# A change to a kernel

A Trainium2 kernel in raw Bass. Each change is traced through the code before it is run; then its result is given, and at the end why.

## The inputs

From the reference program:

~~~python
kernel_name = 'mk_adaln_d1_jaxref_r8_c929d4'
~~~

The reference program's inputs, by name, type and shape:

~~~text
L0_attn_x: float32 [16, 256, 128]
L0_attn_ln1_w: float32 [128]
L0_attn_Wq: float32 [128, 128]
L0_attn_Wk: float32 [128, 128]
L0_attn_Wv: float32 [128, 128]
L0_attn_rel_bias: float32 [32, 16]
L0_attn_scale: float32 [16]
L0_attn_Wo: float32 [128, 128]
L0_attn_ln2_w: float32 [128]
L0_attn_W1: float32 [128, 512]
L0_attn_W2: float32 [512, 128]
L0_ffn_gate_w: float32 [32, 128]
L0_ffn_w1: float32 [32, 128, 96]
L0_ffn_w3: float32 [32, 128, 96]
L0_ffn_w2: float32 [32, 96, 128]
L0_ffn_e_bias: float32 [32]
L0_c: float32 [16, 128]
L0_wmod: float32 [128, 768]
~~~

## The kernel

This version passes the check below. Parts that the changes do not touch are left out, as marked.

~~~python
from contextlib import ExitStack
import numpy as np
import concourse.bass as bass
from concourse import mybir
ALU = mybir.AluOpType
ACT = mybir.ActivationFunctionType
F32 = mybir.dt.float32
BF16 = mybir.dt.bfloat16
I32 = mybir.dt.int32
U32 = mybir.dt.uint32
AX_X = mybir.AxisListType.X
RMAX = bass.bass_isa.ReduceOp.max
P = 128
NB, SEQ, D = 16, 256, 128
TPB = SEQ // P
NT = NB * TPB
H, HD = 16, 8
HID = 512
NBUCKET, MAXDIST = 32, 128
NE, TOPK, INNER = 32, 4, 96
# ... lines 21 to 35 left out
GROUP = 4
NPAIR = NB // 2
S_A, S_B = 0, 2
# ... lines 39 to 50 left out
def build(nc, x, ln1_w, Wq, Wk, Wv, rel_bias, scale, Wo, ln2_w, W1, W2, gate_w, w1, w3, w2, e_bias, c, wmod,
          onehot, out):
    ctx = ExitStack()
    with ctx:
# ... lines 55 to 76 left out
        w2s = sb("w2s", [P, HID // P, D])
# ... lines 78 to 95 left out
        Y = sb("Y", [P, NT, D])
# ... lines 97 to 103 left out
        rstd = sb("rstd", [P, NT])
        st1 = sb("st1", [P, NT])
        st2 = sb("st2", [P, NT])
        XH = sb("XH", [P, TPB, D])
# ... lines 108 to 122 left out
        NARG = 2 * TPB * H + TPB
        arg = sb("arg", [P, NARG])
        rs = sb("rs", [P, NARG])
# ... lines 126 to 131 left out
        YT = sb("YT", [P, H // 4, SEQ])
# ... lines 133 to 136 left out
        YS = [YT[:, 2 * i + 1, :].rearrange("p (t d) -> p t d", t=TPB) for i in range(2)]
        hid = [sb(f"hid{i}", [P, HID // P, SEQ]) for i in range(2)]
        zt = XH
        hid_flat = [hid[i][:, :, :].rearrange("p c t -> p (c t)") for i in range(2)]
# ... lines 141 to 144 left out
        h2_flat = [QKT[:, i * TPB * TOPK * DW:(i + 1) * TPB * TOPK * DW] for i in range(GROUP)]
        ROWS = [f.rearrange("p (t k w) -> p t k w", t=TPB, k=TOPK) for f in h2_flat]
        H2 = [r[:, :, 0, 0:D] for r in ROWS]
# ... lines 148 to 153 left out
        OH = [sb(f"OH{i}", [P, TPB, TOPK, NE], BF16) for i in range(2)]
        OHT = sb("OHT", [P, TPB, TOPK, NE])
        rank = sb("rank", [P, TPB, NE])
        rk = sb("rk", [P, TPB * TOPK])
        wsum = sb("wsum", [P, TPB])
        posi = [sb(f"posi{i}", [P, TPB * TOPK], I32) for i in range(GROUP)]
        mean_g = sb("mean_g", [P, GROUP * TPB])
        rstd_g = sb("rstd_g", [P, GROUP * TPB])
        nmr_g = sb("nmr_g", [P, GROUP * TPB])
        var_g = sb("var_g", [P, GROUP * TPB])
        tg = [sb(f"tg{i}", [P, GROUP * TPB]) for i in range(3)]
        place_no = sb("place_no", [P, NT * TOPK])
# ... lines 166 to 185 left out
        aT = [hid[1][:, 0:2, :].rearrange("p a b -> p (a b)"), YT[:, 2:4, :].rearrange("p a b -> p (a b)")]
        yo = [hid[1][:, 2:4, :].rearrange("p a b -> p (a b)"), YT[:, 0:2, :].rearrange("p a b -> p (a b)")]
        yidx = [sb(f"yidx{i}", [P, XG], I32) for i in range(2)]
        tag = [sb(f"tag{i}", [P, XG, 2]) for i in range(4)]
        G = [f[:, i * TPB * TOPK * D:(i + 1) * TPB * TOPK * D].rearrange("p (t k d) -> p t k d", t=TPB, k=TOPK)
# ... lines 191 to 195 left out
        PS = ctx.enter_context(nc.psum_tensor("PS", [P, 8, 512], F32))
        names = """ld_c ld_wm ident_ready ld_x0 ld_x ld_w ld_v ld_b ld_e pool_c pool_s pool_n
            sc_act sc_dve sc_pe md_pe md_dve wr_mod ld_moda0 ld_moda ld_mod gt_pe gt_dve dr_pe dr_dve wr_dist
            rep_dist0 rep_dist1 rep_dist2 rep_dist3 ld_bias0 ld_bias1 ld_bias2 ld_bias3 bias0
            dve_s flag_ready hm_ready
            xh_ready h_scaled h_ready h_kept xt_done hT_ready qkv_done raw_done sq_done ss_ready rs_done v_ready
            qn_done qkt_done
# ... lines 203 to 212 stand in the diff
        def at(b, *batches):
            return isinstance(b, int) and b in batches
        def bank(b, n=512, m=0):
            return PS[:, b, m:m + n]
# ... lines 217 to 232 stand in the diff
            def __init__(self, eng, name, start=0, alone=False):
                self.eng, self.sem, self.n, self.at, self.alone = eng, s[name], start, 0, alone
            def __call__(self, ins):
# ... lines 236 to 238 left out
            def wait(self):
                self.eng.wait_ge(self.sem, self.at + self.n)
# ... lines 241 to 259 left out
        def mean_var(dve, step, n=NT, mean=mean, var=var, tmp=rstd, st1=st1, st2=st2):
# ... lines 261 to 269 left out
        def load_many(engine, table, at, top, n=8):
            return nc.values_load_multi_w_load_instructions(
                table[:, bass.ds(at, n)], engines=[engine], min_val=0, max_val=top,
                skip_runtime_bounds_check_because="every entry is clamped where the table is made")[1]
        def row_stats(dve, step, src):
            for n in range(NT):
                last = dve.bn_stats(stats[:, n, :], src[:, n, :])
            step(last)
        def tok(buf, b, t=0, n=1):
            return buf[:, bass.ds(b * TPB + t, n), :]
        def tok1(buf, b, t):
            return tok(buf, b, t).rearrange("p a d -> p (a d)")
        @block.sync
        def _(sp):
            sp.dma_start(csb[:, :], c).then_inc(s["ld_c"], 16)
            sp.dma_start(wm, wmod).then_inc(s["ld_wm"], 16)
            sp.dma_start(relb[:, :], rel_bias).then_inc(s["ld_b"], 16)
            sp.dma_start(oneh[:, :], onehot).then_inc(s["ld_b"], 16)
            sp.dma_start(scol[:, :], scale.rearrange("(h a) -> h a", a=1)).then_inc(s["ld_b"], 16)
            sp.dma_start(srep[:, :], scale.rearrange("(h a b) -> h a b", a=1, b=1).to_broadcast([H, HD, 1])
                         ).then_inc(s["ld_b"], 16)
            for dst, src in ((wqkv[:, 0:D], Wq), (wqkv[:, D:2 * D], Wk), (wqkv[:, 2 * D:], Wv),
                             (ln1[:, :], ln1_w.rearrange("(p a) -> p a", a=1)), (gate[:, :], gate_w)):
                sp.dma_start(dst, src).then_inc(s["ld_w"], 16)
            sp.wait_ge(s["md_dve"], 1)
            sp.dma_start(mod_rows, mrow[:, :, :].rearrange("b m d -> b (m d)")).then_inc(s["wr_mod"], 16)
            sp.wait_ge(s["dr_dve"], 2)
            sp.dma_start(dist_row, drow[:, :]).then_inc(s["wr_dist"], 16)
            sp.wait_ge(s["wr_mod"], 16)
            def rows_of_mod(first, n):
                return bass.AP(mod_rows.tensor, first * 6 * D, [[0, P], [6 * D, n], [1, 2 * D]])
            sp.dma_start(moda[:, 0:4, :, :].rearrange("p b m d -> p b (m d)"), rows_of_mod(0, 4)).then_inc(s["ld_moda0"], 16)
            sp.wait_ge(s["wr_dist"], 16)
            def replicate(j):
                sp.dma_start(dist_rep[j::QH, :, :].rearrange("h p l -> p h l"),
                             bass.AP(dist_row.tensor, j * RL, [[0, P], [QH * RL, QH], [1, RL]])
                             ).then_inc(s[f"rep_dist{j}"], 16)
            def skew(j):
                sp.wait_ge(s[f"rep_dist{j}"], 16)
                heads = BIAS[:, 2 * j:2 * j + 2, :].rearrange("p u (i w) -> p (u i) w", w=HW)
                for first, w in ((0, SEQ), (SEQ, P)):
                    src = bass.AP(dist_rep.tensor, j * P * RL + P, [[RL - 1, P], [QH * P * RL, QH], [1, w]])
                    sp.dma_start(heads[:, :, first:first + w], src).then_inc(s[f"ld_bias{j}"], 16)
# ... lines 313 to 318 left out
            sp.dma_start(moda[:, 4:NB, :, :].rearrange("p b m d -> p b (m d)"), rows_of_mod(4, NB - 4)
# ... lines 320 to 322 left out
            for dst, src in (*((wo[g * QH * HD:(g + 1) * QH * HD, :], Wo.rearrange("(c g d) n -> g c d n", c=QH, g=QH)[g])
                               for g in range(QH)),
                             (w1s[:, :], W1), (w2s[:, :, :], W2.rearrange("(c p) d -> p c d", p=P)),
# ... lines 326 to 328 left out
                sp.dma_start(dst, src).then_inc(s["ld_v"], 16)
            sp.wait_ge(s["zero_ready"], 1)
            sp.dma_start(bass.AP(xs.tensor, 0, [[DW, P], [REGION * DW, NE + 1], [1, DW]]),
                         pad_row[:, :].unsqueeze(1).to_broadcast([P, NE + 1, DW])).then_inc(s["zero_done"], 16)
            sp.wait_ge(s["h_ready"], NB)
            sp.dma_start(modb[:, :, :, :].rearrange("p b m d -> p b (m d)"),
                         bass.AP(mod_rows.tensor, 2 * D, [[0, P], [6 * D, NB], [1, 4 * D]])).then_inc(s["ld_mod"], 16)
            sp.wait_ge(s["l_ready"], NB * UNITS + 2)
            w13v = w13.rearrange("p (e g i) -> p e g i", e=NE, g=2)
            sp.dma_start(w13v[:, :, 0, :], w1.rearrange("e d i -> d e i")).then_inc(s["ld_e"], 16)
            sp.dma_start(w13v[:, :, 1, :], w3.rearrange("e d i -> d e i")).then_inc(s["ld_e"], 16)
            sp.wait_ge(s["t_ready"], 1)
            rows_of = treg[0:1, 2:4, :].rearrange("p a b -> p (a b)")
            def rows_at(i):
                return load_many(mybir.EngineType.SP, rows_of, i * XG, DUMMY)
            def load_pair(rows, buf):
                for j in range(2 * XG):
# ... lines 346 to 353 stand in the diff
                i = four * 4
                for pair in range(2):
                    rows = rows_at(i + 2 * pair + 4)
                    sp.wait_ge(s["xt_ev"], i + 2 * pair + 2 + 2)
                    load_pair(rows, 2 * pair)
            for par in range(2):
                sp.wait_ge(s[f"yst{par}"], 16 * XG * XSTEPS // 2)
            ysv = ys[0:YROWS, :].rearrange("(b p t k) d -> b p (t k d)", b=NB, t=TPB, p=P)
            for b in range(NB):
                r = b % len(G)
                if b >= len(G):
                    sp.wait_ge(s[f"g_free{r}"], 1)
                sp.dma_start(G[r].rearrange("p t k d -> p (t k d)"), ysv[b]).then_inc(s[f"g_rows{r}"], 16)
        @block.gpsimd
        def _(pool):
# ... lines 369 to 387 left out
            pool.iota(place_no[:, :], [[P * TPB * TOPK, NB], [1, TPB * TOPK]], base=0, channel_multiplier=TPB * TOPK,
# ... lines 389 to 402 left out
            def scale_h(b, par):
                pool.wait_ge(s["xh_ready"], b + 1)
                settle(pool)
                pool.tensor_tensor(HB[par][:, :, :], XH[:, :, :], moda[:, bass.ds(b, 1), 1, :].to_broadcast([P, TPB, D]),
                                   ALU.mult).then_inc(s["h_scaled"], 1)
            def shift_h(b, par):
                pool.wait_ge(s["h_scaled"], b + 1)
                settle(pool)
                pool.tensor_tensor(HB[par][:, :, :], HB[par][:, :, :],
                                   moda[:, bass.ds(b, 1), 0, :].to_broadcast([P, TPB, D]), ALU.add).then_inc(s["h_ready"], 1)
            def keep_h(b, par):
                pool.wait_ge(s["h_ready"], b + 1)
                settle(pool)
                pool.tensor_copy(tok(Y, b, 0, TPB), HB[par][:, :, :]).then_inc(s["h_kept"], 1)
            def h_rows(b, par):
                if b >= 2:
                    pool.wait_ge(s["hT_ready"], b - 1)
# ... lines 420 to 423 left out
            def squares(b, par):
                pool.wait_ge(s["raw_done"], b + 1)
# ... lines 426 to 429 left out
            def norms(b, hb=None, par=None):
                step = Steps(pool, "pool_n", alone=True)
                step.at = (b - 1) * STEPS_N
# ... lines 433 to 440 left out
                step(pool.tensor_scalar(rs[:, :].bitcast(I32), arg[:, :].bitcast(I32), -0.5, float(0x5f3759df),
                                        ALU.mult, ALU.add))
                for i in range(3):
                    step.wait()
                    step(pool.tensor_tensor(nt1[:, :], rs[:, :], rs[:, :], ALU.mult))
# ... lines 446 to 456 left out
                    last = step(pool.tensor_tensor(rs[:, :], rs[:, :], nt1[:, :], ALU.mult))
                step.wait()
                pool.sem_inc(s["rs_done"], 1)
                assert step.n == STEPS_N, step.n
            def values(b, par):
                pool.wait_ge(s["rs_done"], b + 1)
                if not at(b, 0):
                    pool.wait_ge(s["pv_done"], (b - 1) * 4 + 2)
                settle(pool)
                for t in range(TPB):
                    last = pool.tensor_scalar(V[par][:, t, :, 0:HD].rearrange("p (g c) d -> p c g d", c=QH),
                                              RAW[par][:, t, 2 * D:3 * D].rearrange("p (c g d) -> p c g d", c=QH, g=QH),
                                              rs[:, nqk + t:nqk + t + 1], None, ALU.mult)
# ... lines 470 to 476 left out
            def sequence(b, par, left=NB):
# ... lines 478 to 481 left out
                if left >= 2:
                    squares(b + 2, par)
                    if left >= 4:
                        pool.wait_ge(s["hT_ready"], b + 3)
# ... lines 486 to 498 left out
            pool.wait_ge(s["hT_ready"], 2)
# ... lines 500 to 506 left out
            with pool.Fori(0, 5) as two:
                b = two * 2 + 1
                sequence(b, 1)
# ... lines 510 to 516 stand in the diff
                    pool.wait_ge(s["h2_copies"], b + 1)
                    settle(pool)
                    for t in range(TPB):
                        for k in range(TOPK):
# ... lines 521 to 534 stand in the diff
                settle(pool)
                for j in range(XG):
                    pool.indirect_dma_start(
                        out=ys, out_offset=bass.IndirectOffsetOnAxis(ap=yidx[par][:, j:j + 1], axis=0),
                        in_=yo[par][:, j * P:(j + 1) * P], in_offset=None).then_inc(s[f"yst{par}"], 16)
            with pool.Fori(0, XSTEPS // 2) as two:
# ... lines 541 to 543 left out
        def _(act):
            xv = x.rearrange("b (t p) d -> p (b t) d", p=P)
            act.dma_start(X[:, 0:8, :], xv[:, 0:8, :]).then_inc(s["ld_x0"], 16)
            act.sem_inc(s["exp_done"], 2)
# ... lines 548 to 551 left out
            def make_hT(b, par):
                act.wait_ge(s["xt_done"], b + 1)
                if not at(b, 0, 1):
                    act.wait_ge(s["qkv_done"], b - 1)
# ... lines 556 to 558 left out
                last.then_inc(s["hT_ready"], 1)
            def raw(b, par):
                act.wait_ge(s["qkv_done"], b + 1)
                act.activation(RAW[par][:, :, :], PS[:, PRE:PRE + TPB, 0:3 * D], ACT.Copy).then_inc(s["raw_done"], 1)
            def qk_heads(b, par):
# ... lines 564 to 568 left out
                last.then_inc(s["qkt_act"], 1)
# ... lines 570 to 574 left out
            def context(b, half):
                act.wait_ge(s["pv_done"], b * 4 + 2 * half + 2 + 2)
                if half == 0 and not at(b, 0):
# ... lines 578 to 585 left out
            def sequence(b, par, first=False, left=NB):
                exp(b, 0)
                exp(b, 1)
                if not first:
# ... lines 590 to 599 left out
                if not first:
# ... lines 601 to 614 left out
            sequence(0, 0, first=True)
            with act.Fori(0, 5) as two:
# ... lines 617 to 619 left out
            for left in range(4, -1, -1):
                sequence(NB - 1 - left, left % 2 ^ 1, left=left)
            context(NB - 1, 1)
            yn_T(NB - 1)
# ... lines 624 to 630 stand in the diff
                act.activation(mT[n % 2], bank(0, SEQ), ACT.Copy).then_inc(s["m_tev"], 1)
            def relu(b, n):
# ... lines 633 to 641 stand in the diff
                                          scale=rstd_g[:, c_:c_ + 1])
                last.then_inc(s["xn_ready"], 1)
            def routed(b, n):
                act.wait_ge(s["r_t"], b + 1)
                act.activation(H2T[n % 2], bank(4, SEQ), ACT.Copy).then_inc(s["r_tev"], 1)
# ... lines 647 to 675 stand in the diff
                act.wait_ge(s["a_dve"], i + 1)
                act.activation(sg[par].rearrange("p (a b i) -> p a b i", a=2, b=2),
                               PS[:, 2 + 2 * par:4 + 2 * par, 0:4 * INNER]
                               .rearrange("p a (b g i) -> p a b g i", b=2, g=2)[:, :, :, 0, :],
# ... lines 680 to 684 left out
            act.sem_inc(s["at_act"], 2)
# ... lines 686 to 690 left out
            with act.Fori(0, XSTEPS // 4 - 1) as four:
                for n in range(4):
                    step(four * 4 + n, n % 2)
# ... lines 694 to 696 left out
            for b in range(NB):
                act.wait_ge(s["acc_ready"], b + 1)
# ... lines 699 to 702 left out
        def _(pe):
            pe.sem_inc(s["pv_done"], 2)
# ... lines 705 to 716 left out
            def h_T(b, par):
                pe.wait_ge(s["h_ready"], b + 1)
                if not at(b, 0):
                    pe.wait_ge(s["hT_ready"], b)
                if not at(b, 0, 1, 2):
                    pe.wait_ge(s["yt_ready"], 2 * (b - 3) + 1)
# ... lines 723 to 738 stand in the diff
                for qk in range(2):
                    for t in range(TPB):
                        last = pe.transpose(bank(PRE, P, qk * SEQ + t * P), QKN[:, (qk * TPB + t) * P:(qk * TPB + t + 1) * P],
                                            ident[:, :])
# ... lines 743 to 746 left out
            def pair(b, par, j):
                if j == 0:
                    pe.wait_ge(s["qkt_act"], b + 1)
                if j == 2:
                    pe.wait_ge(s["qkt_dve"], b + 1)
                pe.wait_ge(s["l_ready"], b * UNITS + 2 * j + 2)
                for quad in range(QH):
                    r = slice(quad * QH * HD, (quad + 1) * QH * HD)
                    pe.matmul(bank(S_A + quad, SEQ), KT[par][r, 0:P], QM[par][r, j, :], start=True, stop=True)
                for quad in range(QH):
                    r = slice(quad * QH * HD, (quad + 1) * QH * HD)
                    last = pe.matmul(bank(S_A + quad, P, SEQ), KT[par][r, P:SEQ], QM[par][r, j, P:SEQ],
                                     start=True, stop=True)
                    if quad == 1:
                        last.then_inc(s["qk_done"], 1)
                last.then_inc(s["qk_done"], 1)
            def products(b, par, g, h_done=None):
                pe.wait_ge(s["exp_done"], b * UNITS + 2 * g + 2 + 2)
                if g == 0:
                    pe.wait_ge(s["v_ready"], b + 1)
                    pe.wait_ge(s["hT_ready"], h_done)
                    if not at(b, 0):
                        pe.wait_ge(s["yt_ready"], 2 * b - 1)
                if g == 2 and not at(b, 0):
                    pe.wait_ge(s["y_ready"], b)
# ... lines 772 to 783 left out
            def ctx_T(b, heads=None):
                pe.wait_ge(s["yt_ready"], 2 * b + 2)
                if heads is not None:
                    pe.wait_ge(s["qkt_act"], heads)
                    pe.wait_ge(s["qkt_dve"], heads)
# ... lines 789 to 800 left out
                    last = pe.matmul(bank(CTX + 1, P, SEQ + t * P), YNT[:, t * P:(t + 1) * P], wo[:, :], start=True, stop=True)
                last.then_inc(s["o5_done"], 1)
            def sequence(b, par, first=False, left=NB):
# ... lines 804 to 810 stand in the diff
                    qk_T(b + 1, b + 3 if left >= 2 else NB)
                pair(b, par, 2)
                products(b, par, 1)
                if not first:
                    ctx_T(b - 1, b + 2 if left >= 1 else NB)
                pair(b, par, 3)
                if not first:
                    yn_T(b - 1)
                if left >= 3:
# ... lines 820 to 825 stand in the diff
            h_T(0, 0)
            qkv(0, 0)
            h_T(1, 1)
            qkv(1, 1)
            h_T(2, 0)
            qk_T(0, 2)
            pair(0, 0, 0)
            sequence(0, 0, first=True)
            pe.wait_ge(s["ld_v"], 16 * 9)
            with pe.Fori(0, 5) as two:
# ... lines 836 to 840 left out
            products(NB - 1, 1, 3)
# ... lines 842 to 846 left out
            def m_transposes(b, n):
                pe.wait_ge(s["ys_staged"], b + 1)
                for t in range(TPB):
                    last = pe.transpose(bank(0, P, t * P), YS[n % 2][:, t, :], ident[:, :])
                last.then_inc(s["m_t"], 1)
            def hidden(b, n):
                pe.wait_ge(s["m_tev"], b + 1)
                for ch in range(HID // P):
                    last = pe.matmul(bank(1 + ch // 2, SEQ, (ch % 2) * SEQ), w1s[:, ch * P:(ch + 1) * P],
                                     mT[n % 2], start=True, stop=True)
# ... lines 857 to 866 stand in the diff
                pe.wait_ge(s["h2_ready"], b + 1)
                for t in range(TPB):
                    last = pe.transpose(bank(4, P, t * P), H2[n][:, t, :], ident[:, :])
                last.then_inc(s["r_t"], 1)
                pe.wait_ge(s["r_tev"], b + 1)
                for t in range(TPB):
                    last = pe.matmul(bank(5, NE, t * NE), H2T[n % 2][:, t * P:(t + 1) * P], gateT[:, :],
                                     start=True, stop=True)
                last.then_inc(s["r_lg"], 1)
            def count(at, left, right, start=False):
                for k in range(TOPK):
                    last = pe.matmul(bank(6, NE, at * NE), left[:, :], right[:, k, :], start=start and k == 0, stop=True,
# ... lines 879 to 883 left out
            def ranks(b, n):
                pe.wait_ge(s["r_mask"], b + 1)
                if not at(b, 0):
                    all_before(n + 1)
                    count(1, rest, OH[(n + 1) % 2][:, 1, :, :])
# ... lines 889 to 915 stand in the diff
            pe.wait_ge(s["tv_ready"], 1)
            for j in range(4):
                last = pe.matmul(PS[0:1, 1, j * P:(j + 1) * P], tv[:, j:j + 1], ident[:, :], start=True, stop=True)
# ... lines 919 to 927 left out
            def rows_T(i, buf, turn):
                pe.wait_ge(s[f"x_rows{buf}"], 16 * XG * (turn + 1))
# ... lines 930 to 932 left out
            def gate_up(i, par, experts):
# ... lines 934 to 936 left out
                for j, e in enumerate(experts):
                    last = pe.matmul(bank(2 + 2 * par + j // 2, 2 * INNER, (j % 2) * 2 * INNER),
                                     xgT[par][:, j * P:(j + 1) * P], w13[:, bass.ds(e * (2 * INNER), 2 * INNER)],
# ... lines 940 to 947 left out
            def down(i, par, experts):
# ... lines 949 to 951 left out
                for j, e in enumerate(experts):
                    last = pe.matmul(bank(6 + par, P, j * P), aT[par][0:INNER, j * P:(j + 1) * P], w2f[:, bass.ds(e * D, D)],
                                     start=True, stop=True)
                last.then_inc(s["y_pe"], 1)
            pe.sem_inc(s["y_pe"], 2)
            def experts(i, n):
                return load_many(mybir.EngineType.PE, e_of, i * XG, NE - 1, n * XG)
            def eight_steps(i, turn, now=None, ahead=None, left=XSTEPS):
                first = now is not None
                if first:
# ... lines 962 to 966 left out
                for n in range(8):
# ... lines 968 to 970 left out
                    if left >= n + 2:
                        rows_T(m + 2, (n + 2) % 4, turn + (n + 2) // 4)
                    a_T(m, par)
                    if not first or n > 0:
# ... lines 975 to 983 left out
            with pe.Fori(1, XSTEPS // 8 - 1) as eight:
# ... lines 985 to 990 left out
            for b in range(NB):
                if summed_on_pe(b):
                    r = b % len(G)
                    pe.wait_ge(s[f"g_rows{r}"], 16 * (b // len(G) + 1))
                    if n >= 4:
                        pe.wait_ge(s["acc_s"], n - 4 + 1)
                    for k in range(TOPK):
                        last = pe.matmul(bank(n % 4, SEQ), ident[:, :], G[r][:, :, k, :], start=(k == 0), stop=(k == TOPK - 1))
                    last.then_inc(s["ks_pe"], 1)
                    if b + len(G) < NB:
                        pe.wait_ge(s["ks_pe"], n + 1)
                        pe.sem_inc(s[f"g_free{r}"], 1)
                    n += 1
        @block.vector
        def _(dve):
            st = Steps(dve, "dve_s")
            dve.sem_inc(s["l_ready"], 2)
            dve.sem_inc(s["z_done"], 1)
            dve.sem_inc(s["xt_ev"], 2)
            dve.sem_inc(s["a_dve"], 2)
            dve.sem_inc(s["y_ev"], 2)
# ... lines 1012 to 1053 left out
            def q_heads(b, par):
                dve.wait_ge(s["qkt_done"], 2 * b + 2)
                dve.tensor_tensor(QM[par][:, 2:QH, 0:SEQ - 1],
                                  bank(PRE + 1, SEQ - 1, 1).unsqueeze(1).to_broadcast([P, QH - 2, SEQ - 1]),
                                  hmask[:, 2:QH].unsqueeze(2).to_broadcast([P, QH - 2, SEQ - 1]), ALU.mult
                                  ).then_inc(s["qkt_dve"], 1)
            def add(b, u):
# ... lines 1061 to 1063 left out
                at = S_A if u % 2 == 0 else S_B
# ... lines 1065 to 1085 left out
            def y_rows(b):
                dve.wait_ge(s["o5_done"], b + 1)
                dve.wait_ge(s["h_kept"], b + 1)
                dve.tensor_tensor(tok(Y, b, 0, TPB), bank(CTX + 1, SEQ, SEQ).rearrange("p (t d) -> p t d", t=TPB),
                                  tok(Y, b, 0, TPB), ALU.add).then_inc(s["y_ready"], 1)
                dve.wait_ge(s["y_ready"], b + 1)
# ... lines 1092 to 1168 left out
            dve.sem_inc(s["hm_ready"], 1)
# ... lines 1170 to 1189 left out
            layer_stats(8, NT - 8)
# ... lines 1191 to 1198 left out
            rsqrt(dve, st, rs[:, :], arg[:, :], nt1[:, :], nt2[:, :])
            st.wait()
            dve.sem_inc(s["rs_done"], 1)
# ... lines 1202 to 1204 left out
            layer_roots(8, NT - 8)
# ... lines 1206 to 1209 left out
            sequence(0, 0, first=True)
            dve.wait_ge(s["ld_v"], 16 * 9)
            dve.tensor_scalar(w1s[:, :], w1s[:, :], ln2[:, 0:1], None, ALU.mult).then_inc(s["w1_scaled"], 1)
            with dve.Fori(0, 5) as two:
# ... lines 1214 to 1220 left out
            dve.wait_ge(s["y_ready"], NB)
# ... lines 1222 to 1227 left out
            rsqrt(dve, st, rstd[:, :], var[:, :], st1[:, :], st2[:, :])
            st.wait()
            dve.wait_ge(s["ld_mod"], 16)
            STEPS_M, STEPS_R, STEPS_G = 4, 11, 17
            def mlp_out(b, n, j):
                step = Steps(dve, "m_s")
# ... lines 1234 to 1241 stand in the diff
                                       ALU.mult))
                step.wait()
                step(dve.tensor_tensor(tok(X, b, 0, TPB), tok(X, b, 0, TPB), zt[:, :, :], ALU.add))
                step.wait()
                settle(dve)
                for t in range(TPB):
                    step(dve.bn_stats(stats[:, j * TPB + t, :], tok1(X, b, t)))
                step.wait()
                assert step.n == STEPS_M, step.n
            def group_stats(g, n):
                step = Steps(dve, "rg_s")
                step.at = g * STEPS_G
# ... lines 1254 to 1259 left out
                dve.scalar_tensor_tensor(nmr_g[:, 0:n], mean_g[:, 0:n], -1.0, rstd_g[:, 0:n], ALU.mult, ALU.mult
                                         ).then_inc(s["ln_ready"], 1)
                assert step.n == STEPS_G, step.n
            def modulated(b, n):
                step = Steps(dve, "h_s")
                step.at = b
                dve.wait_ge(s["xn_ready"], b + 1)
                step(dve.tensor_tensor(H2[n], H2[n], modb[:, bass.ds(b, 1), 2, :].to_broadcast([P, TPB, D]), ALU.mult))
                step.wait()
                dve.tensor_tensor(H2[n], H2[n], modb[:, bass.ds(b, 1), 1, :].to_broadcast([P, TPB, D]),
                                  ALU.add).then_inc(s["h2_ready"], 1)
            ids = nt1[:, 0:TPB * TOPK]
            oht = OHT[:, :, :, :].rearrange("p t k e -> p (t k) e")
            def pick(b, j):
                step = Steps(dve, "rt_s")
                step.at = b * STEPS_R
                dve.wait_ge(s["r_th"], b + 1)
                step(dve.tensor_scalar(score[:, :, :], th[j % 2][:, :, :], 0.5, 0.5, ALU.mult, ALU.add))
                step.wait()
                step(dve.tensor_tensor(sel[:, :, :], score[:, :, :], ebias[:, :].unsqueeze(1).to_broadcast([P, TPB, NE]), ALU.add))
                step.wait()
                settle(dve)
                for t in range(TPB):
                    last = dve.max(top[:, t, :], sel[:, t, :])
                step(last)
                step.wait()
                settle(dve)
                for t in range(TPB):
                    last = dve.max_index(topi[:, t, :], top[:, t, :], sel[:, t, :])
                step(last)
                step.wait()
                step(dve.tensor_copy(ids.rearrange("p (t k) -> p t k", t=TPB), topi[:, :, 0:TOPK]))
                step.wait()
                dve.tensor_tensor(OH[j % 2][:, :, :, :].rearrange("p t k e -> p (t k) e"),
                                  iota_e[:, :].unsqueeze(1).to_broadcast([P, TPB * TOPK, NE]),
                                  ids.unsqueeze(2).to_broadcast([P, TPB * TOPK, NE]), ALU.is_equal
                                  ).then_inc(s["r_mask"], 1)
                dve.wait_ge(s["r_mask"], b + 1)
                step(dve.tensor_tensor(OHT[:, :, :, :], OH[j % 2][:, :, :, :],
                                       score[:, :, :].unsqueeze(2).to_broadcast([P, TPB, TOPK, NE]), ALU.mult))
                step.wait()
                step(dve.tensor_reduce(rk[:, :], oht, AX_X, ALU.add))
                step.wait()
                step(dve.tensor_reduce(wsum[:, :], rk[:, :].rearrange("p (t k) -> p t k", t=TPB), AX_X, ALU.add))
                step.wait()
                step(dve.reciprocal(wsum[:, :], wsum[:, :]))
                step.wait()
                dve.tensor_tensor(ROWS[j][:, :, :, D],
                                  rk[:, :].rearrange("p (t k) -> p t k", t=TPB),
                                  wsum[:, :].unsqueeze(2).to_broadcast([P, TPB, TOPK]), ALU.mult)
                assert step.n == STEPS_R - 2, step.n
            def place(b, j):
                step = Steps(dve, "rt_s", start=STEPS_R - 2)
                step.at = b * STEPS_R
                dve.wait_ge(s["r_rank"], b + 1)
                step(dve.tensor_tensor(OHT[:, :, :, :], OH[j % 2][:, :, :, :],
                                       bank(6, TPB * NE).rearrange("p (t e) -> p t e", t=TPB).unsqueeze(2)
                                       .to_broadcast([P, TPB, TOPK, NE]), ALU.mult))
                step.wait()
                step(dve.tensor_reduce(rk[:, :], oht, AX_X, ALU.add))
                step.wait()
# ... lines 1321 to 1344 stand in the diff
            st.wait()
            st(dve.tensor_scalar(over[:, :], cnt[:, :], -float(P), 0.0, ALU.add, ALU.max))
            st(dve.tensor_scalar(cnti[:, :], cnt[:, :], float(P - 1), None, ALU.add))
# ... lines 1348 to 1386 left out
            def rows_ev(i, par, buf, first=False):
                dve.wait_ge(s["xt_pe"], i + 1)
                if not first:
                    dve.wait_ge(s["y_ev"], i - 4 + 1 + 2)
                dve.tensor_copy(tag[buf][:, :, 0], xg[buf][:, :, D])
                dve.tensor_tensor(tag[buf][:, :, 1], xg[buf][:, :, D + 1], slot_no[:, bass.ds(i * XG, XG)], ALU.min)
# ... lines 1393 to 1400 left out
            def y_evac(i, par, buf, turns=None):
# ... lines 1402 to 1407 left out
                dve.tensor_tensor(yidx[par][:, :], tag[buf][:, :, 1], twice[:, bass.ds(i * XG, XG)], ALU.max
                                  ).then_inc(s["y_ev"], 1)
            def step(i, n, turns, left=XSTEPS):
                if left >= 1:
                    act_mul(i + 1, (n + 1) % 2)
                if left >= 2:
                    rows_ev(i + 2, n % 2, (n + 2) % 4, first=at(i, 0, 1))
                if not at(i, 0):
                    y_evac(i - 1, (n + 1) % 2, (n + 3) % 4, None if at(i, 1, 2) else turns)
            for i in range(2):
                rows_ev(i, i, i, first=True)
# ... lines 1419 to 1421 left out
            with dve.Fori(1, XSTEPS // 4 - 1) as four:
                for n in range(4):
                    step(four * 4 + n, n, four * 2 + (n - 1) // 2)
# ... lines 1425 to 1429 left out
            for b in range(NB):
                r, o = b % len(G), acc[b % 4]
                if summed_on_pe(b):
                    dve.wait_ge(s["ks_pe"], n + 1)
                    dve.tensor_tensor(o, bank(n % 4, SEQ).rearrange("p (t d) -> p t d", t=TPB),
                                      modb[:, b:b + 1, 3, :].to_broadcast([P, TPB, D]), ALU.mult).then_inc(s["acc_s"], 1)
                    n += 1
                    dve.wait_ge(s["acc_s"], n)
                else:
                    g = G[r]
                    dve.wait_ge(s[f"g_rows{r}"], 16 * (b // len(G) + 1))
                    dve.tensor_tensor(g[:, :, 0:2, :], g[:, :, 0:2, :], g[:, :, 2:4, :], ALU.add).then_inc(s["sum_s"], 1)
                    dve.wait_ge(s["sum_s"], 3 * m + 1)
                    dve.tensor_tensor(o, g[:, :, 0, :], g[:, :, 1, :], ALU.add).then_inc(s["sum_s"], 1)
                    dve.wait_ge(s["sum_s"], 3 * m + 2)
                    if b + len(G) < NB:
                        dve.sem_inc(s[f"g_free{r}"], 1)
                    dve.tensor_tensor(o, o, modb[:, b:b + 1, 3, :].to_broadcast([P, TPB, D]), ALU.mult).then_inc(s["sum_s"], 1)
                    m += 1
                    dve.wait_ge(s["sum_s"], 3 * m)
                dve.tensor_tensor(tok(X, b, 0, TPB), tok(X, b, 0, TPB), o, ALU.add).then_inc(s["acc_ready"], 1)
# ... lines 1451 to 1470 left out
~~~

## The check

Each version is built for the chip and then run in the instruction-level simulator with its race detector on. The run must end, and the outputs must be finite and agree with the reference within bounds. A version can fail by a data race, a semaphore race, a deadlock, NaN or inf, wrong values, a read of memory that it has not written, or a refusal by the build. The simulator fills memory that was never written with NaN and refuses most reads of bytes that still belong to an earlier tile.

## Change 1, to the kernel above

~~~diff
--- before.py
+++ after.py
@@ -203,10 +203,10 @@
             qkt_act qkt_dve qk_done l_ready g_max g_in g_dve exp_done pv_done yt_ready o2_done o3_done o4_done
             ynt_ready o5_done y_ready
             c_s ys_staged m_t m_tev m_hid relu_act w1_scaled m_z z_done
-            m_s h_s rt_s rg_s h2_free h2_ready r_t r_tev r_lg r_th r_mask r_rank ln_ready xn_ready  pos_ready
+            m_s h_s rt_s rg_s h2_ready r_t r_tev r_lg r_th r_mask r_rank ln_ready xn_ready  pos_ready
              cnt_pe zero_ready zero_done  x_rows0 x_rows1 x_rows2 x_rows3  tv_pe tv_ready t_ready tw_pe tw_ready
             xt_pe xt_ev gu_pe sg_act a_dve at_pe at_act y_pe y_ev yst0 yst1 settled
-             acc_s sum_s acc_ready ost0 ost1 ost2 ost3 ks_pe scat0 scat1 h2_copies""".split()
+             acc_s sum_s acc_ready ost0 ost1 ost2 ost3 ks_pe scat0 scat1 scat2 scat3 h2_copies""".split()
         names += [f"g_rows{i}" for i in range(len(G))] + [f"g_free{i}" for i in range(len(G))]
         s = {n: sem(n) for n in names}
         block = ctx.enter_context(nc.Block())
@@ -217,16 +217,19 @@
         def pair_of(b, n):
             return [(b, n), (b + 1, n + 1)]
         def all_turns(eng, turn):
-            pairs = [pair_of(2 * k, 2 * (k % 2)) for k in range(NPAIR)] + [[]]
-            turn(pairs[0], [], pairs[1], 0)
-            turn(pairs[1], pairs[0], pairs[2], 1)
-            turn(pairs[2], pairs[1], pairs[3], 2)
+            pairs = [pair_of(2 * k, 2 * (k % 2)) for k in range(NPAIR)]
+            def pair(k):
+                return pairs[k] if 0 <= k < NPAIR else []
+            def one(k):
+                turn(pair(k), pair(k - 1), pair(k - 2), pair(k + 1), k - 1, (k - 1) // 2)
+            for k in range(3):
+                one(k)
             with eng.Fori(0, NPAIR // 2 - 2) as four:
                 b = four * 4
-                turn(pair_of(b + 6, 2), pair_of(b + 4, 0), pair_of(b + 8, 0), four * 2 + 3)
-                turn(pair_of(b + 8, 0), pair_of(b + 6, 2), pair_of(b + 10, 2), four * 2 + 4)
-            turn(pairs[-2], pairs[-3], [], NPAIR - 1)
-            turn([], pairs[-2], [], NPAIR)
+                turn(pair_of(b + 6, 2), pair_of(b + 4, 0), pair_of(b + 2, 2), pair_of(b + 8, 0), four * 2 + 2, four + 1)
+                turn(pair_of(b + 8, 0), pair_of(b + 6, 2), pair_of(b + 4, 0), pair_of(b + 10, 2), four * 2 + 3, four + 1)
+            for k in range(NPAIR - 1, NPAIR + 2):
+                one(k)
         def settle(eng):
             eng.sem_inc(s["settled"], 1)
         class Steps:
@@ -346,8 +349,8 @@
                     sp.dma_start(xg[buf + j // XG][:, j % XG, :],
                                  xs[bass.ds(rows[j], P), :]).then_inc(s[f"x_rows{buf + j // XG}"], 16)
             first, second = rows_at(0), rows_at(2)
-            sp.wait_ge(s["scat0"], 16 * NT * TOPK // 2)
-            sp.wait_ge(s["scat1"], 16 * NT * TOPK // 2)
+            for i in range(GROUP):
+                sp.wait_ge(s[f"scat{i}"], 16 * NT * TOPK // GROUP)
             load_pair(first, 0)
             load_pair(second, 2)
             with sp.Fori(0, XSTEPS // 4 - 1) as four:
@@ -510,7 +513,7 @@
                 sequence(b + 1, 0)
             for left in range(4, -1, -1):
                 sequence(NB - 1 - left, left % 2 ^ 1, left)
-            def scatter(g, first=False):
+            def scatter(g):
                 for j in range(GROUP):
                     b = g * GROUP + j
                     pool.wait_ge(s["pos_ready"], b + 1)
@@ -521,14 +524,9 @@
                             pool.indirect_dma_start(
                                 out=xs, out_offset=bass.IndirectOffsetOnAxis(
                                     ap=posi[j][:, t * TOPK + k:t * TOPK + k + 1], axis=0),
-                                in_=ROWS[j][:, t, k, :], in_offset=None).then_inc(s[f"scat{j % 2}"], 16)
-                    if not first or j > 0:
-                        pool.wait_ge(s[f"scat{(j + 1) % 2}"], (g * GROUP + j + 1) // 2 * (TPB * TOPK * 16))
-                        pool.sem_inc(s["h2_free"], 1)
+                                in_=ROWS[j][:, t, k, :], in_offset=None).then_inc(s[f"scat{j}"], 16)
             pool.wait_ge(s["zero_done"], 16)
-            pool.sem_inc(s["h2_free"], GROUP)
-            scatter(0, first=True)
-            with pool.Fori(1, NB // GROUP) as g:
+            with pool.Fori(0, NB // GROUP) as g:
                 scatter(g)
             def y_rows(i, par):
                 pool.wait_ge(s["y_ev"], i + 1 + 2)
@@ -624,7 +622,7 @@
             def stage(b, n):
                 act.wait_ge(s["y_ready"], b + 1)
                 if not at(b, 0, 1):
-                    act.wait_ge(s["z_done"], b)
+                    act.wait_ge(s["m_t"], b - 1)
                 act.activation(YS[n % 2], tok(Y, b, 0, TPB), ACT.Copy).then_inc(s["ys_staged"], 1)
             def m_evac(b, n):
                 act.wait_ge(s["m_t"], b + 1)
@@ -633,9 +631,10 @@
                 act.wait_ge(s["m_hid"], b + 1)
                 act.activation(hid[n % 2][:, :, :].rearrange("p (a c) t -> p a (c t)", a=2), PS[:, 1:3, :],
                                ACT.Relu).then_inc(s["relu_act"], 1)
-            def normal(b, n, k):
+            def normal(b, n, k, used):
                 act.wait_ge(s["ln_ready"], k + 1)
-                act.wait_ge(s["h2_free"], b + 1)
+                if not at(b, 0, 1, 2, 3):
+                    act.wait_ge(s[f"scat{n}"], used * (16 * TPB * TOPK))
                 for t in range(TPB):
                     c_ = (n % 2) * TPB + t
                     last = act.activation(H2[n][:, t, :], tok1(X, b, t), ACT.Identity, bias=nmr_g[:, c_:c_ + 1],
@@ -647,29 +646,26 @@
                 act.wait_ge(s["r_lg"], b + 1)
                 act.activation(th[n % 2][:, :, :].rearrange("p t e -> p (t e)"), bank(5, TPB * NE),
                                ACT.Tanh, scale=0.5).then_inc(s["r_th"], 1)
+            def copies(b, n):
                 act.activation(ROWS[n][:, :, 1:TOPK, 0:D], H2[n].unsqueeze(2).to_broadcast([P, TPB, TOPK - 1, D]),
                                ACT.Copy)
                 act.activation(ROWS[n][:, :, :, D + 1], place_no[:, bass.ds(b * TPB * TOPK, TPB * TOPK)]
                                .rearrange("p (t k) -> p t k", t=TPB), ACT.Copy).then_inc(s["h2_copies"], 1)
-            def turn(ms, rs, nxt, k):
-                if ms:
-                    relu(*ms[0])
-                if rs:
-                    routed(*rs[1])
-                if ms:
-                    stage(*ms[1])
-                    m_evac(*ms[1])
-                    if nxt:
-                        stage(*nxt[0])
-                    relu(*ms[1])
-                    normal(*ms[0], k)
-                    normal(*ms[1], k)
-                    if nxt:
-                        m_evac(*nxt[0])
-                    routed(*ms[0])
+            def turn(products, rows, places, nxt, k, used):
+                for batch in products:
+                    m_evac(*batch)
+                    relu(*batch)
+                for batch in rows:
+                    normal(*batch, k, used)
+                for batch in nxt:
+                    stage(*batch)
+                for batch in rows:
+                    routed(*batch)
+                for batch in rows:
+                    copies(*batch)
             act.wait_ge(s["o2_done"], NB)
             stage(0, 0)
-            m_evac(0, 0)
+            stage(1, 1)
             all_turns(act, turn)
             def silu(i, par):
                 act.wait_ge(s["gu_pe"], i + 1)
@@ -723,16 +719,18 @@
                 for t in range(TPB):
                     last = pe.transpose(bank(CTX, P, t * P), HB[par][:, t, :], ident[:, :])
                 last.then_inc(s["xt_done"], 1)
-            def qkv(b, par):
-                pe.wait_ge(s["hT_ready"], b + 1)
-                if at(b, 1):
-                    pe.wait_ge(s["raw_done"], 1)
-                elif not at(b, 0):
-                    pe.wait_ge(s["qkt_act"], b - 1)
-                    pe.wait_ge(s["qkt_dve"], b - 1)
-                for t in range(TPB):
+            def qkv(b, par, tiles=range(TPB)):
+                if 0 in tiles:
+                    pe.wait_ge(s["hT_ready"], b + 1)
+                    if at(b, 1):
+                        pe.wait_ge(s["raw_done"], 1)
+                    elif not at(b, 0):
+                        pe.wait_ge(s["qkt_act"], b - 1)
+                        pe.wait_ge(s["qkt_dve"], b - 1)
+                for t in tiles:
                     last = pe.matmul(bank(PRE + t, 3 * D), hT[par][:, t * P:(t + 1) * P], wqkv[:, :], start=True, stop=True)
-                last.then_inc(s["qkv_done"], 1)
+                if TPB - 1 in tiles:
+                    last.then_inc(s["qkv_done"], 1)
             def qk_T(b, raws):
                 pe.wait_ge(s["qn_done"], b + 1)
                 pe.wait_ge(s["raw_done"], raws)
@@ -804,7 +802,7 @@
                 if not first:
                     products(b - 1, 1 - par, 3)
                 if left >= 2:
-                    qkv(b + 2, par)
+                    qkv(b + 2, par, range(TPB) if first else [1])
                 pair(b, par, 1)
                 products(b, par, 0, b + 3 if left >= 2 else NB)
                 if left >= 1:
@@ -820,6 +818,8 @@
                     h_T(b + 3, 1 - par)
                 if not first:
                     y_out(b - 1)
+                if left >= 3:
+                    qkv(b + 3, 1 - par, [0])
                 if left >= 1:
                     pair(b + 1, 1 - par, 0)
                 products(b, par, 2)
@@ -857,10 +857,13 @@
                 last.then_inc(s["m_hid"], 1)
             def mlp_out(b, n):
                 pe.wait_ge(s["relu_act"], b + 1)
-                pe.wait_ge(s["z_done"], b + 1)
+                if at(b, 1):
+                    pe.wait_ge(s["y_ready"], NB)
+                elif not at(b, 0):
+                    pe.wait_ge(s["z_done"], b)
                 for t in range(TPB):
                     for ch in range(HID // P):
-                        last = pe.matmul(bank(3, P, t * P), hid[n % 2][:, ch, t * P:(t + 1) * P], w2s[:, ch, :],
+                        last = pe.matmul(bank(3 + 4 * (n % 2), P, t * P), hid[n % 2][:, ch, t * P:(t + 1) * P], w2s[:, ch, :],
                                          start=(ch == 0), stop=(ch == HID // P - 1))
                 last.then_inc(s["m_z"], 1)
             def logits(b, n):
@@ -889,27 +892,19 @@
                 count(0, tri, OH[n % 2][:, 0, :, :], start=at(b, 0))
                 count(1, onesb, OH[n % 2][:, 0, :, :])
                 count(1, tri, OH[n % 2][:, 1, :, :]).then_inc(s["r_rank"], 1)
-            def turn(ms, rs, nxt, k):
-                if rs:
-                    logits(*rs[1])
-                if ms:
-                    mlp_out(*ms[0])
-                    m_transposes(*ms[1])
-                if rs:
-                    ranks(*rs[0])
-                if ms:
-                    hidden(*ms[1])
-                    if nxt:
-                        m_transposes(*nxt[0])
-                    mlp_out(*ms[1])
-                if rs:
-                    ranks(*rs[1])
-                if nxt:
-                    hidden(*nxt[0])
-                if ms:
-                    logits(*ms[0])
-            m_transposes(0, 0)
-            hidden(0, 0)
+            def turn(products, rows, places, nxt, k, used):
+                for i in range(2):
+                    if products:
+                        m_transposes(*products[i])
+                        hidden(*products[i])
+                    if places and i == 0:
+                        ranks(*places[0])
+                    if products:
+                        mlp_out(*products[i])
+                if places:
+                    ranks(*places[1])
+                for batch in rows:
+                    logits(*batch)
             all_turns(pe, turn)
             pe.wait_ge(s["pos_ready"], NB)
             all_before(NB - 1).then_inc(s["cnt_pe"], 1)
@@ -1234,8 +1229,8 @@
                 step.at = b * STEPS_M
                 dve.wait_ge(s["m_z"], b + 1)
                 for t in range(TPB):
-                    last = dve.scalar_tensor_tensor(zt[:, t, :], bank(3, P, t * P), rstd[:, bass.ds(b * TPB + t, 1)],
-                                                    YS[n % 2][:, t, :], ALU.mult, ALU.add)
+                    last = dve.scalar_tensor_tensor(zt[:, t, :], bank(3 + 4 * (n % 2), P, t * P), rstd[:, bass.ds(b * TPB + t, 1)],
+                                                    tok1(Y, b, t), ALU.mult, ALU.add)
                 last.then_inc(s["z_done"], 1)
                 dve.wait_ge(s["z_done"], b + 1 + 1)
                 step(dve.tensor_tensor(zt[:, :, :], zt[:, :, :], modb[:, bass.ds(b, 1), 0, :].to_broadcast([P, TPB, D]),
@@ -1321,24 +1316,24 @@
                 dve.scalar_tensor_tensor(posi[j][:, :], ids, float(REGION), rk[:, :], ALU.mult, ALU.add
                                          ).then_inc(s["pos_ready"], 1)
                 assert step.n == STEPS_R, step.n
-            def turn(ms, rs, nxt, k):
-                if rs:
-                    pick(*rs[0])
-                if ms:
-                    mlp_out(*ms[0], 0)
-                if rs:
-                    place(*rs[0])
-                if ms:
-                    mlp_out(*ms[1], 1)
+            def turn(products, rows, places, nxt, k, used):
+                for i in range(2):
+                    if places and i == 0:
+                        pick(*places[0])
+                    if rows:
+                        mlp_out(*rows[i], i)
+                    if places and i == 0:
+                        place(*places[0])
+                if rows:
                     group_stats(k, 2 * TPB)
-                if rs:
-                    pick(*rs[1])
-                if ms:
-                    modulated(*ms[0])
-                if rs:
-                    place(*rs[1])
-                if ms:
-                    modulated(*ms[1])
+                if places:
+                    pick(*places[1])
+                if rows:
+                    modulated(*rows[0])
+                if places:
+                    place(*places[1])
+                if rows:
+                    modulated(*rows[1])
             all_turns(dve, turn)
             dve.wait_ge(s["cnt_pe"], 1)
             st(dve.tensor_copy(cnt[:, :], bank(6, NE)))
~~~

### Trace

1. Hunks in order.
- Names: `h2_free` goes; `scat2`, `scat3` come.
- `all_turns`: three-stage schedule (products, rows, places) plus `nxt`, `k`, `used`.
- SP: waits on four `scat` semaphores.
- Pool `scatter`: one semaphore per `j`, no completion waits, `Fori(0, 4)`.
- ACT: `stage` waits `m_t`; `normal` waits `scat{n}`; `copies` split off; new `turn`; `stage(1, 1)` up front.
- PE `qkv`: tile 0 of batch b+3 moves to the end of sequence b.
- PE `mlp_out`: banks 3 and 7, new waits. PE `turn` reordered.
- DVE: `mlp_out` reads bank 3/7 and `Y`; `turn` reordered.

2. Indices. NPAIR = 8. Static k = 0, 1, 2, then `Fori(0, 2)`, then k = 7, 8, 9. At four = 0 the first call has products 6,7, rows 4,5, places 2,3, nxt 8,9, k argument 2, used 1; `one(3)` would give 2 and 1. The second is pair 4: argument 3, used 1. At four = 1: pair 5 gives 4 and 2, pair 6 gives 5 and 2. `one(7)` gives 6 and 3. Slots `n` follow `2 * (k % 2)`. Closed: every pair gets one visit per stage, and int tests such as `at(b, 0)` in `ranks` meet b = 0 in static k = 2.

3. Scatter counts. Each batch adds 8 * 16 = 128 to `scat{j}`. `normal(4, 0)` waits 1 * 128 (batch 0), `normal(8, 0)` 256, `normal(12, 0)` 384. Could a later scatter fill an earlier count? Batch 4's scatter follows its own `normal`, so only batch 0's eight DMAs can make 128, and the full multiple is what the Trainium skill asks for ("DMA: Bandwidth & Descriptors"). SP waits 16 * 32 * 4 / 4 = 512 = 4 * 128. The `posi[j]` rewrite in `place(b+4)` follows `normal(b+4)`, logits and ranks, hence the same wait. So does the weight column written in `pick(b+4)`.

4. Did `h2_free` carry anything else? It ordered ACT after `zero_done`. Pool itself keeps `pool.wait_ge(s["zero_done"], 16)` before the scatters, so the write to `xs` stays ordered. `place_no` is made by Pool before its batch work; ACT reaches it through `h_ready`, `xt_done`. Whether `pad_row` has an alias is in lines left out.

5. YS. `stage(b)` waits `m_t` >= b-1, which is batch b-2's transpose; the only other reader was DVE, which now reads `tok1(Y, b, t)`, the same F32 values. `stage(1, 1)` writes `YT[:, 3]` after `o2_done` NB. Is YT free by then? The printed guard in `context` sits under `half == 0` only, so one count frees all of YT; the count's own line is left out. Y's `y_ready` NB is waited by DVE before the loop.

6. Banks 3 and 7. `z_done` starts at 1; PE batch b waits `z_done` >= b, so DVE batch b-2 has read its bank. Batch 2 waits 2 (batch 0 read bank 3), batch 3 waits 3 (batch 1 read bank 7). Bank 7 against the last `y_rows`, which reads `bank(CTX + 1, SEQ, SEQ)`: batch 1 waits `y_ready` NB. Batch 0 in bank 3 follows all attention products, which followed the reads of the scores. Counts stay in bank 6, and a start clears only its own bank, so they survive.

7. Other buffers. Banks 1,2: `hidden(b+1)` waits `m_tev`, and ACT issues `m_evac(b+1)` after `relu(b)`. Bank 0: `m_transposes(b+1)` follows `hidden(b)`, which waited for the evacuation. `th[0]`: `routed(2)` needs `h2_ready` 3, from `modulated(2)`, after `pick(0)` and `pick(1)`; `routed(3)` likewise. `OH[0]` is rewritten in `pick(2)` after `place(1)`, so `ranks(1)` is finished; `OH[1]` in `pick(3)` after `place(2)`. Bank 6: `ranks(b+1)` needs `r_mask` b+2, after `place(b)`. `nmr_g` is rewritten after both `modulated` waited for `xn_ready`.

8. Cycle test, turn 0: PE does batches 0, 1; ACT evacuates both, then `stage(2)` on m_t 1 and `stage(3)` on m_t 2. Turn 1: PE `mlp_out(2)` waits z_done 2 from DVE `mlp_out(0)`, which needs m_z 1 only. ACT reaches `normal(0)` after relu(3); DVE `group_stats(0)` follows its `mlp_out(1)`. Logits 0, 1 then meet `routed`. Turn 2: DVE `pick(0)` has r_th; PE `ranks(0)` comes after hidden(4), whose staging was in turn 1; DVE `mlp_out(2)`, `place(0)`, `mlp_out(3)` feed z_done 4 and 5; `ranks(1)` meets `pick(1)`; `modulated(3)` follows `place(1)`. Middle turns repeat this, with `normal(b+4)` waiting on scatters placed a turn earlier. Turn 8: rows 14,15 and places 12,13. Turn 9: places 14,15. No cycle.

9. Early `qkv` tile 0. In sequence b it waits `hT_ready` b+4, `qkt_act` and `qkt_dve` b+2. Bank PRE: `qk_T(b+1)` waited `raw_done` b+3, and its output is read once both qkt counts hold. `ctx_T(b-1)` waits on the same counts, so it may borrow these banks; its result feeds the normalising step, then `yn_T`, then `y_out(b-1)`, already issued, whose matmul reads YNT. Nothing printed writes PRE between tile 0 and tile 1. First sequence: whole qkv(2), then tile 0 of 3. Last: tile 0 of 15 at b = 12, tile 1 at b = 13. `qkv_done` comes once per batch.

10. Does the new wait close a cycle? PE now needs `make_hT(b+3)` before it issues `pair(b+1, 0)`. `make_hT(b+3)` waits `xt_done` b+4 (issued just above) and `qkv_done` b+2 (older). If ACT calls it in its sequence b, all preceding exps of batch b have their `pair(b, 1..3)` issued, and `context(b, 0)` has its products. If ACT called it after `exp(b+1, 0)`, the engines would lock. The ACT order is in lines left out. `h_T(b+3)` standing in PE sequence b, behind `yt_ready` 2b+1 from ACT's sequence b, suggests the former but does not prove it.

11. Semaphores: net one more name. The scatter queue may hold up to 32 indirect DMAs, since `normal` bounds it at four batches; the Trainium skill names a descriptor carveout but gives no count that this must break.

12. Weighing. The printed lines show no fault. The riskiest new access is `qkv(b + 3, 1 - par, [0])`: its data side closes with the `hT_ready`, `qkt_act` and `qkt_dve` waits and, for the result of `ctx_T(b-1)`, with the wait of `yn_T(b-1)` for the normalising step; its liveness rests on the unseen place of `make_hT`. The next is bank 7, closed by `pe.wait_ge(s["y_ready"], NB)`. The forecast is a pass, with a deadlock as the main alternative.

Verdict before the run: it passes the check (chance of passing: 80 in 100).

### Result

The version passed the check. It also gave the right result on a Trainium2 chip.

## Why change 1 passed

A near version failed with a data race:

~~~text
PsumBankConflict: PSUM bank conflict (core 0): PE WRITE(PS) and the earlier DVE READ(PS) both use PSUM bank 7, partitions 0-31, and nothing orders them: the earlier instruction is DVE instruction #431 and engine PE is only synchronized with DVE instructions through #430.
Prior Instruction I-7649 : DVE TensorTensor wait:S[h_kept]>=16 out=[dt.float32@Y_set+3840:[[4096, 128], [1, 256]]] in=[dt.float32@PS_set+3840:[[4096, 128], [1, 256]], dt.float32@Y_set+3840:[[4096, 128], [1, 256]]] op=AluOpType.add  update:S[y_ready]++1
[cut]
~~~

From that version to this one:

~~~diff
--- before.py
+++ after.py
@@ -720,14 +720,16 @@
                     last = pe.transpose(bank(CTX, P, t * P), HB[par][:, t, :], ident[:, :])
                 last.then_inc(s["xt_done"], 1)
-            def qkv(b, par):
-                pe.wait_ge(s["hT_ready"], b + 1)
-                if at(b, 1):
-                    pe.wait_ge(s["raw_done"], 1)
-                elif not at(b, 0):
-                    pe.wait_ge(s["qkt_act"], b - 1)
-                    pe.wait_ge(s["qkt_dve"], b - 1)
-                for t in range(TPB):
+            def qkv(b, par, tiles=range(TPB)):
+                if 0 in tiles:
+                    pe.wait_ge(s["hT_ready"], b + 1)
+                    if at(b, 1):
+                        pe.wait_ge(s["raw_done"], 1)
+                    elif not at(b, 0):
+                        pe.wait_ge(s["qkt_act"], b - 1)
+                        pe.wait_ge(s["qkt_dve"], b - 1)
+                for t in tiles:
                     last = pe.matmul(bank(PRE + t, 3 * D), hT[par][:, t * P:(t + 1) * P], wqkv[:, :], start=True, stop=True)
-                last.then_inc(s["qkv_done"], 1)
+                if TPB - 1 in tiles:
+                    last.then_inc(s["qkv_done"], 1)
             def qk_T(b, raws):
                 pe.wait_ge(s["qn_done"], b + 1)
@@ -801,5 +803,5 @@
                     products(b - 1, 1 - par, 3)
                 if left >= 2:
-                    qkv(b + 2, par)
+                    qkv(b + 2, par, range(TPB) if first else [1])
                 pair(b, par, 1)
                 products(b, par, 0, b + 3 if left >= 2 else NB)
@@ -817,4 +819,6 @@
                 if not first:
                     y_out(b - 1)
+                if left >= 3:
+                    qkv(b + 3, 1 - par, [0])
                 if left >= 1:
                     pair(b + 1, 1 - par, 0)
@@ -854,5 +858,7 @@
             def mlp_out(b, n):
                 pe.wait_ge(s["relu_act"], b + 1)
-                if not at(b, 0, 1):
+                if at(b, 1):
+                    pe.wait_ge(s["y_ready"], NB)
+                elif not at(b, 0):
                     pe.wait_ge(s["z_done"], b)
                 for t in range(TPB):
~~~

The easiest place to break is the new second output bank. `bank(3 + 4 * (n % 2), P, t * P)` sends odd batches to bank 7, columns 0 to 255. Attention's last `y_rows` reads `bank(CTX + 1, SEQ, SEQ)`, whose element offset 3840 in the message is 7 * 512 + 256, so bank 7, columns 256 to 511. The columns are disjoint, but the message reports a conflict per bank, and the Trainium skill's PSUM page says that disjoint columns of one bank and quadrant still collide.

Batch 1 is the first to write bank 7. Here it meets `pe.wait_ge(s["y_ready"], NB)`, and each of the sixteen `y_rows` adds one to `y_ready`, so all those reads are over. Later batches follow on PE and wait `z_done` for batch b-2.

The near version had `if not at(b, 0, 1):` around the `z_done` wait, so nothing made batch 1 wait for the last DVE read of bank 7. Its message names DVE #431, which waits `h_kept` >= 16 and updates `y_ready`: that is `y_rows(15)`, with PE synchronised only through #430. The unnamed PE writer is likely `mlp_out(1)`. Batch 0 needs no such wait because it writes bank 3. The kernel before the change kept this product in bank 3 for every batch.

The trace in hindsight. Step 6 decided it: it placed the last `y_rows` read in bank 7 and closed it with "batch 1 waits `y_ready` NB", the very line the near version lacked. Its counts recount: `z_done` starts at 1, so 2 and 3 cover batches 0 and 1.



Steps 4, 5, 9 and 10 leaned on left-out lines: an alias of `pad_row`, the count that frees `YT`, the consumer behind `ctx_T`, and the place of `make_hT` in ACT's sequence. The simulator pass settles that the early `qkv` tile causes no deadlock there. The correct chip result adds that this run completed there; it does not show whether the queue ever held the 32 scatters that step 11 allowed.

To carry over. When a product is spread onto a second PSUM bank, find the last access that the preceding phase makes to that bank by another engine, whatever its columns, and check that the first write there waits for it.
